# A change to a kernel

A Trainium2 kernel in raw Bass. Each change is traced through the code before it is run; then its result is given, and at the end why.

## The inputs

From the reference program:

~~~python
kernel_name = 'mk_flamingo_gated_d1_seqx_r8_33b8e8'
~~~

The reference program's inputs, by name, type and shape:

~~~text
x: float32 [32, 128, 128]
ctx_1024: float32 [32, 128, 128]
g_xattn: float32 [1]
g_ffn: float32 [1]
L0_xattn_w_out: float32 [128, 128]
L0_xattn_b_out: float32 [128]
L0_ffn_Wg: float32 [128, 8]
L0_ffn_W1: float32 [8, 128, 512]
L0_ffn_b1: float32 [8, 512]
L0_ffn_W2: float32 [8, 512, 128]
L0_ffn_b2: float32 [8, 128]
~~~

## The kernel

This version passes the check below. Parts that the changes do not touch are left out, as marked.

~~~python
from contextlib import ExitStack
import concourse.bass as bass
from concourse import mybir
F32 = mybir.dt.float32
BF16 = mybir.dt.bfloat16
I32 = mybir.dt.int32
U32 = mybir.dt.uint32
ALU = mybir.AluOpType
ACT = mybir.ActivationFunctionType
AX = mybir.AxisListType
P = 128
HD = 8
LN_EPS = 1e-5
GATE_EPS = 1e-9
def flamingo_layer(nc, x, ctx, g_xattn, g_ffn, w_out, b_out, Wg, W1, b1, W2, b2, out):
    B, S, D = x.shape
    E = Wg.shape[1]
    FF = W1.shape[2]
    T = B * S
    K = 2
    CAP = 2 * K * T // E
    H = D // HD
# ... lines 23 to 28 stand in the diff
    REGION = 2 * T + P
    PAD_ROW = E * REGION
    NT = 72
    assert NT % 4 == 0 and NT * P > K * T + (E - 1) * (P - 1) and S == P and D == P
    ROW = D + 1
    NZ = K * T // (4 * P)
    assert NZ == 3 * 5 + 1
    CH = 4
    CHUNKS = (0, 2, 8, 14, 20, 26, B)
    NC = B // CH
    xs_dram = nc.dram_tensor("expert_rows", [PAD_ROW + P, ROW], F32, kind="Internal").ap()
    y_dram = nc.dram_tensor("choice_rows", [K * T, D], F32, kind="Internal").ap()
    with ExitStack() as es:
        def sb(name, shape, dt=F32):
            return es.enter_context(nc.sbuf_tensor(name, shape, dt))
# ... lines 44 to 52 stand in the diff
        ident_b = sb("ident_b", [P, P], BF16)
        row_i = sb("row_i", [P, J], I32)
        row_head = sb("row_head", [P, J], I32)
        lane_i = sb("lane_i", [P, J], I32)
        lane_low = sb("lane_low", [P, J], I32)
        head_mask = sb("head_mask", [P, J])
        pick = sb("pick", [P, J, P], BF16)
        before = sb("before", [P, 2, P], BF16)
        every = sb("every", [P, 2, P], BF16)
        neg_half = sb("neg_half", [P, 1])
        iota8 = sb("iota8", [P, 8])
        ids = sb("ids", [P, B, 2], I32)
        carry0 = sb("carry0", [P, 2 * E])
        zeros = sb("zeros", [P, 512])
        pad = sb("pad", [P, ROW])
        wout_sb = sb("wout_sb", [P, D])
        wout_p = sb("wout_p", [P, D])
        woutT = sb("woutT", [P, D])
        bias_out = sb("bias_out", [P, D])
        gates = sb("gates", [P, 2])
        tanh_g = sb("tanh_g", [P, 2])
        wg_sb = sb("wg_sb", [P, E])
        ED = FF + D + NF
        ex_sb = sb("ex_sb", [P, E, ED])
        w2_sb = sb("w2_sb", [P, E * NF * D])
        b1_rows = sb("b1_rows", [E * NF, P])
        x_all = sb("x_all", [P, B * D])
        ctx_all = sb("ctx_all", [P, B * D])
        st1 = sb("st1", [P, 2, 6])
        mv1 = sb("mv1", [P, 2, 2])
        ve1 = sb("ve1", [P, 2])
        rstd1 = sb("rstd1", [P, 2])
        st2 = sb("st2", [P, 2, 6])
        mv2 = sb("mv2", [P, 2, 2])
        ve2 = sb("ve2", [P, 2])
        rstd2 = sb("rstd2", [P, 2])
        xn = sb("xn", [P, 2, D])
        kT = sb("kT", [P, KQ, P])
        qT = sb("qT", [P, KQ, J, P])
        values = sb("values", [P, 2, 2, 2, G, 32])
        negmax = sb("negmax", [P, 2, G, 32], BF16)
        mT = sb("mT", [P, 2, P], BF16)
        probs = sb("probs", [P, 2, G, J * P])
        oS = sb("oS", [P, 2, 2 * P])
# ... lines 97 to 103 stand in the diff
        chosen = sb("chosen", [P, 2, 2, E], BF16)
# ... lines 105 to 111 stand in the diff
        gsum = sb("gsum", [P, B])
        gden = sb("gden", [P, B])
        gden2 = sb("gden2", [P, B])
        gw = sb("gw", [P, 2, B])
        grec = sb("grec", [P, B])
        n_first = sb("n_first", [1, E])
# ... lines 118 to 120 left out
        nt_i = sb("nt_i", [1, E], I32)
        nt_sh = sb("nt_sh", [1, E], I32)
        nt_f = sb("nt_f", [1, E])
        pair_i = sb("pair_i", [1, E, E], I32)
        earlier = sb("earlier", [1, E, E])
# ... lines 126 to 140 left out
        expert_tab = sb("expert_tab", [1, NT], I32)
        row_tab = sb("row_tab", [1, NT], I32)
        pad_tab = sb("pad_tab", [1, E], I32)
        xt = sb("xt", [P, 4, ROW])
        dest = sb("dest", [P, 4, 1], U32)
        xtT = sb("xtT", [P, 2, P])
        ex_cur = sb("ex_cur", [P, 4, ED])
        hT = sb("hT", [P, 2, NF, P])
        y_s = sb("y_s", [P, 4, D])
# ... lines 150 to 164 stand in the diff
        x_loaded = [sem(f"x_loaded{k}") for k in range(len(CHUNKS) - 1)]
        ctx_loaded = [sem(f"ctx_loaded{k}") for k in range(len(CHUNKS) - 1)]
        wout_ordered = sem("wout_ordered")
        tanh_done, woutT_psum, b1T_psum, prep_done = sem("tanh_done"), sem("woutT_psum"), sem("b1T_psum"), sem("prep_done")
        zeroed = sem("zeroed")
        row_done, negmax_clear = sem("row_done"), sem("negmax_clear")
        ln1_stats, ln1_aggr, ln1_var, ln1_rstd, xn_ready = sem("ln1_stats"), sem("ln1_aggr"), sem("ln1_var"), sem("ln1_rstd"), sem("xn_ready")
        xb_done = sem("xb_done")
        qkT_psum, qkT_ready, values_ready = sem("qkT_psum"), sem("qkT_ready"), sem("values_ready")
        oS_ready, oT_psum, attn_ready, attnT_psum = sem("oS_ready"), sem("oT_psum"), sem("attn_ready"), sem("attnT_psum")
        s_ready, max_done, m_psum, mT_ready = sem("s_ready"), sem("max_done"), sem("m_psum"), sem("mT_ready")
        e_ready, exp_done, o_ready = sem("e_ready"), sem("exp_done"), sem("o_ready")
        rsum_done, aT_ready, proj_ready = sem("rsum_done"), sem("aT_ready"), sem("proj_ready")
        x1_done, ln2_stats, ln2_aggr, ln2_var, ln2_rstd = sem("x1_done"), sem("ln2_stats"), sem("ln2_aggr"), sem("ln2_var"), sem("ln2_rstd")
        xn2_ready, xn2T_psum, xn2T_ready = sem("xn2_ready"), sem("xn2T_psum"), sem("xn2T_ready")
        logit_ready, lg_done, chosen_done = sem("logit_ready"), sem("lg_done"), sem("chosen_done")
# ... lines 181 to 187 stand in the diff
        xt_loaded = [sem(f"xt_loaded{v}") for v in range(4)]
        xt_psum, xtT_ready, ex_ready, dest_ready = sem("xt_psum"), sem("xtT_ready"), sem("ex_ready"), sem("dest_ready")
        h_psum, hT_ready, y_psum = sem("h_psum"), sem("hT_ready"), sem("y_psum")
        y_ready = [sem(f"y_ready{v}") for v in range(4)]
        y_out = [sem(f"y_out{v}") for v in range(4)]
        yc_loaded = [sem(f"yc_loaded{k}") for k in range(NC)]
        fin_step, fin_done = sem("fin_step"), sem("fin_done")
        stored = sem("stored")
        def at(s, scale=1, plus=0):
            return s * scale + plus
        def wait(eng, semaphore, value):
            if isinstance(value, int) and value < 1:
                return
            eng.wait_ge(semaphore, value)
        def wait_alone(eng, semaphore, value):
            eng.wait_ge(const_done, 1)
            eng.wait_ge(semaphore, value)
        def cols(s, width=P):
# ... lines 206 to 219 stand in the diff
        def tiles(eng, early, front, back):
            NI = NT // 4
            def turn(i, v, ahead):
                for part, k in ((early, 2), (front, 1), (back, 0)):
                    if v + k < 4 or ahead:
                        part(i + (v + k) // 4, (v + k) % 4)
# ... lines 226 to 230 left out
            with eng.Fori(1, NI - 1) as i:
# ... lines 232 to 237 left out
        def _(sp):
# ... lines 239 to 242 left out
            def load_sequences(k):
                part = slice(CHUNKS[k], CHUNKS[k + 1])
                sp.dma_start(xa[:, part, :], xv[:, part, :]).then_inc(x_loaded[k], 16)
                sp.dma_start(ca[:, part, :], cv[:, part, :]).then_inc(ctx_loaded[k], 16)
# ... lines 247 to 251 left out
            sp.dma_start(b1_rows[:, :], b1.rearrange("e (c f) -> (e c) f", c=NF)).then_inc(w_loaded, 16)
            sp.dma_start(wg_sb[:, :], Wg).then_inc(w_loaded, 16)
# ... lines 254 to 256 left out
            w2v = W2.rearrange("e (c f) d -> f e c d", c=NF)
            w2s = w2_sb[:, :].rearrange("p (e c d) -> p e c d", e=E, c=NF)
            zrows = y_dram[0:K * T, :].rearrange("(k p r) d -> k p (r d)", p=P, r=4)
            def side_transfer(k):
                pair = slice(k // 2 * 2, k // 2 * 2 + 2)
                if k < E and k % 2 == 0:
                    sp.dma_start(ex_sb[:, pair, 0:FF], w1v[:, pair, :]).then_inc(moe_loaded, 16)
                elif k < E:
                    sp.dma_start(w2s[:, pair], w2v[:, pair]).then_inc(moe_loaded, 16)
                elif k == E:
                    sp.dma_start(ex_sb[:, :, FF:FF + D], b2.partition_broadcast(P)).then_inc(moe_loaded, 16)
# ... lines 268 to 274 stand in the diff
            pipeline(step)
            write_pads(sp, range(0, E, 2))
            sp.dma_start(xs_dram[PAD_ROW:PAD_ROW + P, :], pad[:, :]).then_inc(pads_out, 16)
            sp.wait_ge(table_done, 1)
            first_rows = [sp.value_load(row_tab[0:1, v:v + 1], min_val=0, max_val=PAD_ROW) for v in range(4)]
            sp.wait_ge(pads_out, 16 * (E + 1))
            for v in range(4):
                sp.dma_start(xt[:, v, :], xs_dram[bass.ds(first_rows[v], P), :]).then_inc(xt_loaded[v], 16)
            def load_tile(i, v):
                t = i * 4 + v
                wait(sp, xt_psum, t - 3)
                wait(sp, dest_ready, t - 3)
                r = sp.value_load(row_tab[0:1, bass.ds(t, 1)], min_val=0, max_val=PAD_ROW)
                sp.dma_start(xt[:, v, :], xs_dram[bass.ds(r, P), :]).then_inc(xt_loaded[v], 16)
# ... lines 289 to 303 left out
        def _(pool):
            nc.gpsimd.iota(col_i[:, :], [[1, P]], base=0, channel_multiplier=0)
            nc.gpsimd.iota(diff_i[:, :], [[1, P]], base=0, channel_multiplier=-1)
            nc.gpsimd.iota(ids[:, :, :], [[P, B], [T, 2]], base=0, channel_multiplier=1)
            nc.gpsimd.iota(row_i[:, :], [[0, J]], base=0, channel_multiplier=1)
            nc.gpsimd.iota(lane_i[:, :], [[-1, J]], base=P, channel_multiplier=1)
            nc.gpsimd.memset(negmax[:, :, :, :], 0.0).then_inc(negmax_clear, 1)
            nc.gpsimd.iota(pair_i[:, :, :], [[-1, E], [1, E]], base=0, channel_multiplier=0)
            nc.gpsimd.iota(tile_i[:, :], [[1, NT]], base=0, channel_multiplier=0, allow_small_or_imprecise_dtypes=True)
            nc.gpsimd.iota(pad[:, D:D + 1].bitcast(I32), [[0, 1]], base=K * T, channel_multiplier=1)
            nc.gpsimd.memset(pad[:, 0:D], 0.0)
            nc.gpsimd.memset(every[:, 0, :], 1.0)
            nc.gpsimd.memset(every[:, 1, :], -1.0)
            nc.gpsimd.memset(neg_half[:, :], -0.5)
            for t in (carry[:, 1, :], carry0[:, :]):
                last = nc.gpsimd.iota(t.rearrange("p (k e) -> p k e", k=2), [[-1, 2], [REGION, E]], base=MID, channel_multiplier=0,
                                      allow_small_or_imprecise_dtypes=True)
            last.then_inc(iota_done, 1)
            for j in range(2):
# ... lines 323 to 335 stand in the diff
                    nc.gpsimd.tensor_tensor(rstd1[:, n % 2:n % 2 + 1], ve1[:, n % 2:n % 2 + 1], neg_half[:, :],
                                            ALU.pow).then_inc(ln1_rstd, 1)
                if b is not None:
                    if b == 0:
                        pool.wait_ge(pool_const, 1)
                    if chunk_due(b) is not None:
                        pool.wait_ge(ctx_loaded[chunk_due(b)], 16)
                    wait(pool, o_ready, at(b, 1, -1))
                    by_strip = ctx_all[:, cols(b)].rearrange("p (g s j d) -> p s g j d", g=G, s=2, j=2)
                    for j in range(2):
                        last = nc.gpsimd.tensor_copy(values[:, b % 2, :, j, :, 16 * j:16 * j + HD], by_strip[:, :, :, j, :])
                    last.then_inc(values_ready, 1)
                if a is not None:
                    if a == 0:
                        pool.wait_ge(prep_done, 3)
                    pool.wait_ge(xn_ready, at(a, 1, 1))
                    if d is not None:
                        pool.wait_ge(slot_done, at(d, 1, 1))
                        pool.wait_ge(ids_done, at(d, 1, 1))
                    nc.gpsimd.tensor_tensor(x_all[:, cols(a)], x_all[:, cols(a)], bias_out[:, :], ALU.add).then_inc(xb_done, 1)
                if d is not None:
# ... lines 357 to 366 stand in the diff
            with pool.Fori(1, NT // 4 + 1) as i:
                for v in range(4):
                    wait_alone(pool, y_ready[v], i)
                    nc.gpsimd.indirect_dma_start(y_dram, bass.IndirectOffsetOnAxis(ap=dest[:, v, :], axis=0), y_s[:, v, :],
                                                 None, bounds_check=last_row, oob_is_err=False).then_inc(y_out[v], 16)
        @block.scalar
# ... lines 373 to 415 stand in the diff
            nc.scalar.activation(texp[:, :, :], tdiff[:, :, :], ACT.Exp).then_inc(gexp_done, 1)
            def gelu(i, v):
                t = i * 4 + v
                act.wait_ge(h_psum, t + 1)
                wait(act, y_psum, t - 1)
                for c in range(NF):
                    last = nc.scalar.activation(hT[:, v % 2, c, :], H_BANK[v % 2][:, c * P:c * P + P], ACT.Gelu,
                                                bias=ex_cur[:, v, FF + D + c:FF + D + c + 1])
                last.then_inc(hT_ready, 1)
            for v in range(4):
                gelu(0, v)
            with act.Fori(1, NT // 4) as i:
                for v in range(4):
                    gelu(i, v)
        @block.tensor
        def _(pe):
# ... lines 432 to 441 stand in the diff
                    pe.wait_ge(qkT_ready, at(m, 1, 1))
                    wait(pe, max_done, at(m, 2, h))
                    for j in range(J):
                        for g in (2 * h, 2 * h + 1):
                            strip = slice(32 * g, 32 * g + 32)
# ... lines 447 to 532 stand in the diff
            def early(i, v):
                t = i * 4 + v
                pe.wait_ge(xt_loaded[v], i * 16 + 16)
                wait(pe, xtT_ready, t - 1)
                nc.tensor.transpose(X_BANK[v % 2][:, 0:P], xt[:, v, 0:D], ident[:, :]).then_inc(xt_psum, 1)
            def front(i, v):
# ... lines 539 to 541 left out
                wait(pe, hT_ready, t - 1)
                for c in range(NF):
                    last = nc.tensor.matmul(H_BANK[v % 2][:, c * P:c * P + P], ex_cur[:, v, c * P:c * P + P],
                                            xtT[:, v % 2, :], start=True, stop=True)
                last.then_inc(h_psum, 1)
            def back(i, v):
# ... lines 548 to 552 left out
                else:
                    wait(pe, y_ready[v + 2], i)
                for c in range(NF):
                    last = nc.tensor.matmul(Y_BANK[v % 2][:, 0:D], hT[:, v % 2, c, :],
                                            w2_sb[:, bass.ds(e * (NF * D) + c * D, D)], start=(c == 0), stop=(c == NF - 1))
                last.then_inc(y_psum, 1)
            tiles(pe, early, front, back)
        @block.vector
        def _(dve):
# ... lines 562 to 568 left out
            V.tensor_scalar(ident[:, :], diff_i[:, :], 0.0, None, ALU.is_equal)
            V.tensor_scalar(ident_b[:, :], diff_i[:, :], 0.0, None, ALU.is_equal)
            V.tensor_scalar(before[:, 0, :], diff_i[:, :], 0.0, None, ALU.is_gt)
            V.tensor_scalar(before[:, 1, :], diff_i[:, :], 0.0, -1.0, ALU.is_gt, ALU.mult)
            V.tensor_copy(iota8[:, :], col_i[:, 0:8])
# ... lines 574 to 577 left out
            V.tensor_tensor(head_mask[:, :], row_head[:, :], col_i[:, 0:J], ALU.is_equal)
            V.tensor_scalar(pick[:, :, :], lane_low[:, :].unsqueeze(2).to_broadcast([P, J, P]), 0.0, None, ALU.is_equal).then_inc(const_done, 1)
            dve.wait_ge(const_done, 1)
            dve.wait_ge(negmax_clear, 1)
            dve.wait_ge(tanh_done, 1)
            dve.wait_ge(w_loaded, 64)
# ... lines 584 to 598 stand in the diff
                    dve.wait_ge(s_ready, at(m, 2, h + 1))
                    if h == 0:
                        wait(dve, m_psum, at(m, 1, -1))
# ... lines 602 to 634 stand in the diff
                    V.tensor_scalar(xn[:, n % 2, :], x_all[:, cols(n)], mv1[:, n % 2, 0:1],
# ... lines 636 to 666 stand in the diff
            last_carry = carry[0:1, (B - 1) % 2, :]
            V.tensor_tensor(placed[:, 0:E], last_carry[:, 0:E], carry0[0:1, 0:E], ALU.subtract)
            link(V.tensor_tensor(placed[:, E:2 * E], carry0[0:1, E:2 * E], last_carry[:, E:2 * E], ALU.subtract))
            link(V.tensor_scalar(n_first[:, :], placed[:, 0:E], float(CAP), None, ALU.min))
            link(V.tensor_scalar(n_room[:, :], n_first[:, :], -1.0, float(CAP), ALU.mult, ALU.add))
            link(V.tensor_tensor(n_second[:, :], placed[:, E:2 * E], n_room[:, :], ALU.min))
            link(V.tensor_tensor(n_kept[:, :], n_first[:, :], n_second[:, :], ALU.add))
            link(V.tensor_tensor(r_start[:, :], carry0[0:1, 0:E], n_second[:, :], ALU.subtract))
            V.tensor_tensor(pad_tab[:, :], r_start[:, :], n_kept[:, :], ALU.add).then_inc(pad_tab_done, 1)
            link(V.tensor_scalar(nt_i[:, :], n_kept[:, :], float(P - 1), None, ALU.add))
            link(V.tensor_scalar(nt_sh[:, :], nt_i[:, :], 7, None, ALU.logical_shift_right))
            link(V.tensor_copy(nt_f[:, :], nt_sh[:, :]))
            link(V.tensor_tensor(t_mul[:, :, :], earlier[:, :, :], nt_f[:, :].unsqueeze(1).to_broadcast([1, E, E]), ALU.mult))
            link(V.tensor_reduce(t_first[:, :], t_mul[:, :, :], AX.X, ALU.add))
            link(V.tensor_tensor(t_end[:, :], t_first[:, :], nt_f[:, :], ALU.add))
# ... lines 682 to 694 left out
            V.tensor_scalar(row_tab[:, :], tile_r4[:, :], float(PAD_ROW), None, ALU.add).then_inc(table_done, 1)
            dve.wait_ge(moe_loaded, 16 * 9)
            def early(i, v):
                t = i * 4 + v
                e = dve.value_load(expert_tab[0:1, bass.ds(t, 1)], min_val=0, max_val=E - 1)
                wait(dve, y_ready[v], i)
                wait(dve, hT_ready, t - 3)
                V.tensor_copy(ex_cur[:, v, :], ex_sb[:, bass.ds(e, 1), :].rearrange("p e f -> p (e f)")).then_inc(ex_ready, 1)
                wait(dve, xt_loaded[v], i * 16 + 16)
                wait(dve, y_out[v], i * 16)
                V.tensor_copy(dest[:, v, :], xt[:, v, D:D + 1].bitcast(U32)).then_inc(dest_ready, 1)
                dve.wait_ge(xt_psum, t + 1)
                V.tensor_copy(xtT[:, v % 2, :], X_BANK[v % 2][:, 0:P]).then_inc(xtT_ready, 1)
            def back(i, v):
                t = i * 4 + v
                dve.wait_ge(y_psum, t + 1)
                V.tensor_tensor(y_s[:, v, :], Y_BANK[v % 2][:, 0:D], ex_cur[:, v, FF:FF + D], ALU.add).then_inc(y_ready[v], 1)
# ... lines 712 to 719 left out
            for k in range(NC):
                dve.wait_ge(yc_loaded[k], 16 * K)
                for s in range(CH * k, CH * k + CH):
                    xv = x_all[:, s * D:s * D + D]
                    V.scalar_tensor_tensor(out=xv, in0=yc[:, 0, s, :], scalar=gw[:, 0, s:s + 1], in1=xv, op0=ALU.mult, op1=ALU.add).then_inc(fin_step, 1)
                    dve.wait_ge(fin_step, s + 1)
                    V.scalar_tensor_tensor(out=xv, in0=yc[:, 1, s, :], scalar=gw[:, 1, s:s + 1], in1=xv, op0=ALU.mult, op1=ALU.add).then_inc(fin_done, 1)
# ... lines 727 to 744 left out
~~~

## The check

Each version is built for the chip and then run in the instruction-level simulator with its race detector on. The run must end, and the outputs must be finite and agree with the reference within bounds. A version can fail by a data race, a semaphore race, a deadlock, NaN or inf, wrong values, a read of memory that it has not written, or a refusal by the build. The simulator fills memory that was never written with NaN and refuses most reads of bytes that still belong to an earlier tile.

## Change 1, to the kernel above

~~~diff
--- before.py
+++ after.py
@@ -23,6 +23,7 @@
     G = 4
     J = H // G
     KQ = 3
+    NX = 8
     SCALE = 1.0 / float(D) ** 0.5
     NF = FF // P
     MID = T
@@ -44,9 +45,11 @@
         def sem(name):
             return es.enter_context(nc.semaphore(name))
         S_ALL = es.enter_context(nc.psum_tensor("max_scores", [P, 1024], F32))
-        E_ALL = es.enter_context(nc.psum_tensor("main_scores", [P, 1024], F32))
-        bank = [S_ALL[:, 0:512], S_ALL[:, 512:1024], E_ALL[:, 0:512], E_ALL[:, 512:1024]]
-        bank += [es.enter_context(nc.psum_tensor(f"bank{i}", [P, 512], F32)) for i in range(4, 8)]
+        E_ALL = es.enter_context(nc.psum_tensor("main_scores", [P, 2048], F32))
+        M0 = es.enter_context(nc.psum_tensor("mixed0", [P, 512], F32))
+        M1 = es.enter_context(nc.psum_tensor("mixed1", [P, 512], F32))
+        S_BANK = [S_ALL[:, 512 * i:512 * i + 512] for i in range(2)]
+        E_BANK = [E_ALL[:, 512 * i:512 * i + 512] for i in range(4)]
         col_i = sb("col_i", [P, P], I32)
         diff_i = sb("diff_i", [P, P], I32)
         ident = sb("ident", [P, P])
@@ -97,7 +100,7 @@
         rsum = sb("rsum", [P, 2, H])
         attn = sb("attn", [P, 2, D])
         aT = sb("aT", [P, 2, P])
-        xrow = sb("xrow", [P, 4, 2, ROW])
+        xrow = sb("xrow", [P, NX, 2, ROW])
         xn2T = sb("xn2T", [P, 2, P])
         lg = sb("lg", [P, 2, E])
         topi = sb("topi", [P, 2, 8], U32)
@@ -105,7 +108,7 @@
         carry = sb("carry", [P, 2, 2 * E])
         place = sb("place", [P, 2, E])
         place2 = sb("place2", [P, 2, E])
-        slot_i = sb("slot_i", [P, 4, 2], U32)
+        slot_i = sb("slot_i", [P, NX, 2], U32)
         top_all = sb("top_all", [P, B, 8])
         tdiff = sb("tdiff", [P, B, 8])
         texp = sb("texp", [P, B, 8])
@@ -150,15 +153,13 @@
         yc = sb("yc", [P, K, B, D])
         kT_high = kT[:, :, :].rearrange("p u k -> p (u k)").bitcast(BF16).rearrange("p (u k two) -> p u k two", u=KQ, two=2)[:, :, :, 1]
         qT_high = qT[:, :, :, :].rearrange("p u j q -> p (u j q)").bitcast(BF16).rearrange("p (u j q two) -> p u j q two", u=KQ, j=J, two=2)[:, :, :, :, 1]
-        S_BANK, E_BANK = bank[0:2], bank[2:4]
-        TA = bank[4]
-        TB = bank[5]
-        O_BANK = bank[6]
-        R_BANK = bank[7]
-        PROJ, A_T = O_BANK[:, 256:256 + D], O_BANK[:, 384:384 + P]
-        O_T = TA[:, 2 * P:4 * P].rearrange("p (x k) -> p x k", k=16)
-        TB_max = TB[:, 256:256 + P // 2].bitcast(BF16)
-        X_BANK, H_BANK, Y_BANK = bank[0:2], bank[2:4], bank[4:6]
+        QK_T = M0[:, 0:2 * P]
+        PLACE, CARRY = M0[:, 0:2 * E], M0[:, 2 * E:4 * E]
+        O_T = M0[:, 2 * P:4 * P].rearrange("p (x k) -> p x k", k=16)
+        O_ALL = M1[:, 0:2 * P]
+        A_T, X_T, MAX_T = M1[:, 0:P], M1[:, P:2 * P], M1[:, 256:256 + P // 2].bitcast(BF16)
+        PROJ, LOGIT = M1[:, 320:320 + D], M1[:, 448:448 + E]
+        X_BANK, H_BANK, Y_BANK = S_BANK, E_BANK[0:2], E_BANK[2:4]
         iota_done, const_done, chain = sem("iota_done"), sem("const_done"), sem("chain")
         pool_const = sem("pool_const")
         gate_loaded, w_loaded, moe_loaded = sem("gate_loaded"), sem("w_loaded"), sem("moe_loaded")
@@ -181,7 +182,7 @@
         top_max, top_idx = sem("top_max"), sem("top_idx")
         cum_ready, slot_done = sem("cum_ready"), sem("slot_done")
         place_done, carry_done, picked, ids_done = sem("place_done"), sem("carry_done"), sem("picked"), sem("ids_done")
-        row_out = [sem(f"row_out{u}") for u in range(4)]
+        row_out = [sem(f"row_out{u}") for u in range(NX)]
         gexp_ready, gexp_done = sem("gexp_ready"), sem("gexp_done")
         pad_tab_done = sem("pad_tab_done")
         table_done, pads_out = sem("table_done"), sem("pads_out")
@@ -206,14 +207,16 @@
             return slice(s * width, s * width + width)
         def chunk_due(s):
             return CHUNKS.index(s) if s in CHUNKS[:-1] else None
+        N_AT, A_AT, M_AT, B_AT, P_AT, Q_AT, C_AT, R_AT, K_AT, D_AT = 1, 0, -1, -2, -3, -4, -5, -6, -7, -8
         def pipeline(step):
-            BEHIND = (1, 0, -1, -2, -3, -4, -5, -6, -7)
-            for t in range(-1, B - min(BEHIND)):
-                step(*[t + k if 0 <= t + k < B else None for k in BEHIND])
+            for t in range(-N_AT, B - D_AT):
+                step(t, *[t + k if 0 <= t + k < B else None for k in (N_AT, A_AT, M_AT, B_AT, P_AT, Q_AT, C_AT, R_AT, K_AT, D_AT)])
+        def gone(t, stage):
+            return max(0, min(B, t + stage))
         def write_pads(eng, experts):
             eng.wait_ge(pad_tab_done, 1)
-            for u in range(4):
-                eng.wait_ge(row_out[u], 32 * (B // 4))
+            for u in range(NX):
+                eng.wait_ge(row_out[u], 32 * (B // NX))
             for e in experts:
                 r = eng.value_load(pad_tab[0:1, e:e + 1], min_val=0, max_val=PAD_ROW)
                 eng.dma_start(xs_dram[bass.ds(r, P), :], pad[:, :]).then_inc(pads_out, 16)
@@ -268,7 +271,7 @@
                 elif k <= E + NZ:
                     sp.dma_start(zrows[k - E - 1], zeros[:, :]).then_inc(zeroed, 16)
             sp.wait_ge(pool_const, 1)
-            def step(n, a, m, b, p, q, c, r, d):
+            def step(t, n, a, m, b, p, q, c, r, k, d):
                 if a is not None and a >= 2:
                     sp.wait_ge(qkT_ready, a)
                     side_transfer(a - 2)
@@ -323,13 +326,13 @@
                 nc.gpsimd.memset(values[:, :, :, j, :, 16 * (1 - j):16 * (2 - j)], 0.0)
                 nc.gpsimd.memset(values[:, :, :, j, :, 16 * j + HD:16 * j + 16], 1.0)
             nc.gpsimd.memset(zeros[:, :], 0.0).then_inc(pool_const, 1)
-            def step(n, a, m, b, p, q, c, r, d):
+            def step(t, n, a, m, b, p, q, c, r, k, d):
                 if c is not None:
                     pool.wait_ge(ln2_var, at(c, 1, 1))
                     nc.gpsimd.tensor_tensor(rstd2[:, c % 2:c % 2 + 1], ve2[:, c % 2:c % 2 + 1], neg_half[:, :],
                                             ALU.pow).then_inc(ln2_rstd, 1)
-                    wait(pool, row_out[c % 4], c // 4 * 32)
-                    nc.gpsimd.tensor_copy(xrow[:, c % 4, :, D:D + 1].bitcast(I32),
+                    wait(pool, row_out[c % NX], c // NX * 32)
+                    nc.gpsimd.tensor_copy(xrow[:, c % NX, :, D:D + 1].bitcast(I32),
                                           ids[:, c:c + 1, :].rearrange("p b k -> p (b k)").unsqueeze(2)).then_inc(ids_done, 1)
                 if n is not None:
                     pool.wait_ge(ln1_var, at(n, 1, 1))
@@ -357,10 +360,10 @@
                     if a is None:
                         pool.wait_ge(slot_done, at(d, 1, 1))
                         pool.wait_ge(ids_done, at(d, 1, 1))
-                    for k in range(2):
+                    for i in range(2):
                         nc.gpsimd.indirect_dma_start(
-                            xs_dram, bass.IndirectOffsetOnAxis(ap=slot_i[:, d % 4, k:k + 1], axis=0),
-                            xrow[:, d % 4, k, :], None).then_inc(row_out[d % 4], 16)
+                            xs_dram, bass.IndirectOffsetOnAxis(ap=slot_i[:, d % NX, i:i + 1], axis=0),
+                            xrow[:, d % NX, i, :], None).then_inc(row_out[d % NX], 16)
             pipeline(step)
             pool.wait_ge(zeroed, 16 * NZ)
             last_row = pool.snap(K * T - 1)
@@ -373,43 +376,46 @@
         def _(act):
             act.wait_ge(gate_loaded, 32)
             nc.scalar.activation(tanh_g[:, :], gates[:, :], ACT.Tanh).then_inc(tanh_done, 1)
-            def step(n, a, m, b, p, q, c, r, d):
+            def step(t, n, a, m, b, p, q, c, r, k, d):
+                if b is not None:
+                    act.wait_ge(m_psum, at(b, 1, 1))
+                    wait(act, attnT_psum, gone(t + 1, C_AT))
+                    wait(act, xn2T_psum, gone(t + 1, R_AT))
+                    wait(act, e_ready, at(b, G, -G))
+                    nc.scalar.copy(mT[:, b % 2, :], MAX_T).then_inc(mT_ready, 1)
                 if c is not None:
                     act.wait_ge(attnT_psum, at(c, 1, 1))
+                    wait(act, xn2T_psum, gone(t + 1, R_AT))
                     wait(act, proj_ready, at(c, 1, -1))
                     nc.scalar.copy(aT[:, c % 2, :], A_T).then_inc(aT_ready, 1)
                 if r is not None:
                     act.wait_ge(xn2T_psum, at(r, 1, 1))
                     wait(act, logit_ready, at(r, 1, -1))
-                    nc.scalar.copy(xn2T[:, r % 2, :], TB[:, P:2 * P]).then_inc(xn2T_ready, 1)
+                    nc.scalar.copy(xn2T[:, r % 2, :], X_T).then_inc(xn2T_ready, 1)
+                if a is not None:
+                    if a == 0:
+                        act.wait_ge(const_done, 1)
+                    act.wait_ge(qkT_psum, at(a, 1, 1))
+                    wait(act, e_ready, at(a, G, -2 * G))
+                    nc.scalar.copy(kT[:, a % KQ, :], QK_T[:, P:2 * P])
+                    for j in range(J):
+                        last = nc.scalar.activation(qT[:, a % KQ, j, :], QK_T[:, 0:P], ACT.Copy, scale=head_mask[:, j:j + 1])
+                    last.then_inc(qkT_ready, 1)
                 def exp(g):
                     if b is None:
                         return
                     act.wait_ge(e_ready, at(b, G, g + 1))
                     if g == 0:
                         wait(act, o_ready, at(b, 1, -1))
-                    nc.scalar.activation(probs[:, b % 2, g, :], E_BANK[g % 2], ACT.Exp, scale=SCALE).then_inc(exp_done, 1)
+                    nc.scalar.activation(probs[:, b % 2, g, :], E_BANK[g], ACT.Exp, scale=SCALE).then_inc(exp_done, 1)
                 exp(0)
                 exp(1)
-                if a is not None:
-                    if a == 0:
-                        act.wait_ge(const_done, 1)
-                    act.wait_ge(qkT_psum, at(a, 1, 1))
-                    wait(act, e_ready, at(a, G, -2 * G))
-                    nc.scalar.copy(kT[:, a % KQ, :], TA[:, P:2 * P])
-                    for j in range(J):
-                        last = nc.scalar.activation(qT[:, a % KQ, j, :], TA[:, 0:P], ACT.Copy, scale=head_mask[:, j:j + 1])
-                    last.then_inc(qkT_ready, 1)
                 exp(2)
-                exp(3)
                 if p is not None:
                     act.wait_ge(o_ready, at(p, 1, 1))
                     wait(act, oT_psum, at(p, 1, -1))
-                    nc.scalar.copy(oS[:, p % 2, :], O_BANK[:, 0:2 * P]).then_inc(oS_ready, 1)
-                if m is not None:
-                    act.wait_ge(m_psum, at(m, 1, 1))
-                    wait(act, e_ready, at(m, G, -G))
-                    nc.scalar.copy(mT[:, m % 2, :], TB_max).then_inc(mT_ready, 1)
+                    nc.scalar.copy(oS[:, p % 2, :], O_ALL).then_inc(oS_ready, 1)
+                exp(3)
             pipeline(step)
             write_pads(act, range(1, E, 2))
             act.wait_ge(gexp_ready, 1)
@@ -432,10 +438,10 @@
             pe.wait_ge(const_done, 1)
             pe.wait_ge(w_loaded, 64)
             pe.wait_ge(wout_ordered, 1)
-            nc.tensor.transpose(TA[:, 0:P], wout_p[:, :], ident[:, :]).then_inc(woutT_psum, 1)
-            nc.tensor.transpose(TB[:, 0:E * NF], b1_rows[:, :], ident[0:E * NF, 0:E * NF]).then_inc(b1T_psum, 1)
+            nc.tensor.transpose(M0[:, 0:P], wout_p[:, :], ident[:, :]).then_inc(woutT_psum, 1)
+            nc.tensor.transpose(M1[:, 0:E * NF], b1_rows[:, :], ident[0:E * NF, 0:E * NF]).then_inc(b1T_psum, 1)
             pe.wait_ge(prep_done, 3)
-            def step(n, a, m, b, p, q, c, r, d):
+            def step(t, n, a, m, b, p, q, c, r, k, d):
                 def max_scores(h):
                     if m is None:
                         return
@@ -447,86 +453,80 @@
                             last = nc.tensor.matmul(S_BANK[g % 2][:, j * P:j * P + P], qT_high[strip, m % KQ, j, :],
                                                     kT_high[strip, m % KQ, :], start=True, stop=True)
                     last.then_inc(s_ready, 1)
-                def main_scores(h):
-                    if b is None:
-                        return
+                max_scores(0)
+                wait(pe, oS_ready, gone(t, P_AT))
+                wait(pe, x1_done, gone(t, C_AT))
+                wait(pe, lg_done, gone(t, R_AT))
+                if b is not None:
+                    pe.wait_ge(max_done, at(b, 2, 2))
+                    nc.tensor.transpose(MAX_T, negmax[:, b % 2, :, :].rearrange("p g j -> p (g j)"), ident_b[:, :]).then_inc(m_psum, 1)
+                if c is not None:
+                    pe.wait_ge(attn_ready, at(c, 1, 1))
+                    nc.tensor.transpose(A_T, attn[:, c % 2, :], ident[:, :]).then_inc(attnT_psum, 1)
+                if r is not None:
+                    pe.wait_ge(xn2_ready, at(r, 1, 1))
+                    nc.tensor.transpose(X_T, xrow[:, r % NX, 0, 0:D], ident[:, :]).then_inc(xn2T_psum, 1)
+                if a is not None:
+                    if chunk_due(a) is not None:
+                        pe.wait_ge(ctx_loaded[chunk_due(a)], 16)
+                    wait(pe, attn_ready, gone(t, Q_AT))
+                    wait(pe, carry_done, gone(t, K_AT))
+                    wait(pe, qkT_ready, at(a))
+                    pe.wait_ge(xn_ready, at(a, 1, 1))
+                    nc.tensor.transpose(QK_T[:, 0:P], xn[:, a % 2, :], ident[:, :])
+                    nc.tensor.transpose(QK_T[:, P:2 * P], ctx_all[:, cols(a)], ident[:, :]).then_inc(qkT_psum, 1)
+                if b is not None:
+                    wait(pe, exp_done, at(b, G))
                     pe.wait_ge(mT_ready, at(b, 1, 1))
-                    wait(pe, exp_done, at(b, G, 2 * h))
-                    for g in (2 * h, 2 * h + 1):
+                    for g in range(G):
                         strip = slice(32 * g, 32 * g + 32)
-                        nc.tensor.matmul(E_BANK[g % 2], kT[strip, b % KQ, :], qT[strip, b % KQ, :, :].rearrange("p j q -> p (j q)"),
+                        nc.tensor.matmul(E_BANK[g], kT[strip, b % KQ, :], qT[strip, b % KQ, :, :].rearrange("p j q -> p (j q)"),
                                          start=True, stop=False, skip_group_check=True)
                     for j in range(J):
-                        for g in (2 * h, 2 * h + 1):
+                        for g in range(G):
                             strip = slice(32 * g, 32 * g + 32)
-                            last = nc.tensor.matmul(E_BANK[g % 2][:, j * P:j * P + P], pick[strip, j, :], mT[strip, b % 2, :],
+                            last = nc.tensor.matmul(E_BANK[g][:, j * P:j * P + P], pick[strip, j, :], mT[strip, b % 2, :],
                                                     start=False, stop=(j == J - 1), skip_group_check=True)
                             if j == J - 1:
                                 last.then_inc(e_ready, 1)
-                def sums(h2):
-                    if p is None:
-                        return
-                    if h2 == 0:
-                        pe.wait_ge(exp_done, at(p, G, G))
-                        pe.wait_ge(values_ready, at(p, 1, 1))
-                        if c is not None:
-                            pe.wait_ge(x1_done, at(c, 1, 1))
-                        wait(pe, oS_ready, at(p))
-                    for j in range(2):
-                        head = (2 * h2 + j) * P
-                        for g in range(G):
-                            last = nc.tensor.matmul(O_BANK[32 * g:32 * g + 32, h2 * P:h2 * P + P], values[:, p % 2, h2, j, g, :],
-                                                    probs[:, p % 2, g, head:head + P],
-                                                    start=(j == 0), stop=(j == 1), skip_group_check=True)
-                    if h2 == 1:
-                        last.then_inc(o_ready, 1)
+                if c is not None or r is not None:
+                    wait(pe, mT_ready, gone(t + 1, B_AT))
+                    wait(pe, aT_ready, gone(t + 1, C_AT))
+                    wait(pe, xn2T_ready, gone(t + 1, R_AT))
                 if c is not None:
-                    pe.wait_ge(attn_ready, at(c, 1, 1))
-                    pe.wait_ge(oS_ready, B if q is None else at(q, 1, 1))
-                    nc.tensor.transpose(A_T, attn[:, c % 2, :], ident[:, :]).then_inc(attnT_psum, 1)
-                if r is not None:
-                    pe.wait_ge(xn2_ready, at(r, 1, 1))
-                    pe.wait_ge(mT_ready, B if b is None else at(b, 1, 1))
-                    nc.tensor.transpose(TB[:, P:2 * P], xrow[:, r % 4, 0, 0:D], ident[:, :]).then_inc(xn2T_psum, 1)
-                if a is not None:
-                    if chunk_due(a) is not None:
-                        pe.wait_ge(ctx_loaded[chunk_due(a)], 16)
-                    pe.wait_ge(xn_ready, at(a, 1, 1))
-                    wait(pe, qkT_ready, at(a))
-                    nc.tensor.transpose(TA[:, 0:P], xn[:, a % 2, :], ident[:, :])
-                    nc.tensor.transpose(TA[:, P:2 * P], ctx_all[:, cols(a)], ident[:, :]).then_inc(qkT_psum, 1)
-                main_scores(0)
-                max_scores(0)
-                if c is not None:
-                    pe.wait_ge(aT_ready, at(c, 1, 1))
                     nc.tensor.matmul(PROJ, aT[:, c % 2, :], woutT[:, :], start=True, stop=True).then_inc(proj_ready, 1)
                 if r is not None:
-                    pe.wait_ge(xn2T_ready, at(r, 1, 1))
-                    wait(pe, slot_done, at(r))
-                    nc.tensor.matmul(R_BANK[:, 0:E], xn2T[:, r % 2, :], wg_sb[:, :], start=True, stop=True).then_inc(logit_ready, 1)
+                    nc.tensor.matmul(LOGIT, xn2T[:, r % 2, :], wg_sb[:, :], start=True, stop=True).then_inc(logit_ready, 1)
                 max_scores(1)
-                main_scores(1)
+                if q is not None or k is not None:
+                    wait(pe, qkT_ready, gone(t + 1, A_AT))
                 if q is not None:
                     pe.wait_ge(oS_ready, at(q, 1, 1))
-                    pe.wait_ge(qkT_ready, B if a is None else at(a, 1, 1))
-                    wait(pe, attn_ready, at(q))
                     for h2 in range(2):
-                        last = nc.tensor.transpose(TA[:, (2 + h2) * P:(3 + h2) * P], oS[:, q % 2, h2 * P:h2 * P + P], ident[:, :])
+                        last = nc.tensor.transpose(M0[:, (2 + h2) * P:(3 + h2) * P], oS[:, q % 2, h2 * P:h2 * P + P], ident[:, :])
                     last.then_inc(oT_psum, 1)
-                sums(0)
-                sums(1)
-                if r is not None:
-                    pe.wait_ge(chosen_done, at(r, 1, 1))
-                    pe.wait_ge(lg_done, at(r, 1, 1))
-                    for k in range(2):
-                        nc.tensor.matmul(R_BANK[:, 64 + k * E:64 + k * E + E], before[:, k, :], chosen[:, r % 2, k, :], start=True, stop=True)
-                        last = nc.tensor.matmul(R_BANK[:, 96 + k * E:96 + k * E + E], every[:, k, :], chosen[:, r % 2, k, :], start=True, stop=True)
+                if k is not None:
+                    pe.wait_ge(chosen_done, at(k, 1, 1))
+                    wait(pe, attn_ready, gone(t, Q_AT))
+                    wait(pe, carry_done, at(k))
+                    for i in range(2):
+                        nc.tensor.matmul(PLACE[:, i * E:i * E + E], before[:, i, :], chosen[:, k % 2, i, :], start=True, stop=True)
+                        last = nc.tensor.matmul(CARRY[:, i * E:i * E + E], every[:, i, :], chosen[:, k % 2, i, :], start=True, stop=True)
                     last.then_inc(cum_ready, 1)
-                if m is not None:
-                    pe.wait_ge(max_done, at(m, 2, 2))
-                    if r is not None:
-                        pe.wait_ge(xn2T_ready, at(r, 1, 1))
-                    nc.tensor.transpose(TB_max, negmax[:, m % 2, :, :].rearrange("p g j -> p (g j)"), ident_b[:, :]).then_inc(m_psum, 1)
+                if p is not None:
+                    pe.wait_ge(exp_done, at(p, G, G))
+                    pe.wait_ge(values_ready, at(p, 1, 1))
+                    wait(pe, mT_ready, gone(t + 1, B_AT))
+                    wait(pe, x1_done, gone(t + 1, C_AT))
+                    wait(pe, lg_done, gone(t + 1, R_AT))
+                    for h2 in range(2):
+                        for j in range(2):
+                            head = (2 * h2 + j) * P
+                            for g in range(G):
+                                last = nc.tensor.matmul(O_ALL[32 * g:32 * g + 32, h2 * P:h2 * P + P], values[:, p % 2, h2, j, g, :],
+                                                        probs[:, p % 2, g, head:head + P],
+                                                        start=(j == 0), stop=(j == 1), skip_group_check=True)
+                    last.then_inc(o_ready, 1)
             pipeline(step)
             pe.wait_ge(table_done, 1)
             pe.wait_ge(moe_loaded, 16 * 9)
@@ -584,15 +584,15 @@
             V.tensor_copy(wout_p[:, :].rearrange("p (s g k) -> p s g k", s=2, g=G),
                           wout_sb[:, :].rearrange("p (g s k) -> p s g k", s=2, g=G)).then_inc(wout_ordered, 1)
             dve.wait_ge(woutT_psum, 1)
-            V.tensor_scalar(woutT[:, :], TA[:, 0:P], tanh_g[:, 0:1], None, ALU.mult).then_inc(prep_done, 1)
+            V.tensor_scalar(woutT[:, :], M0[:, 0:P], tanh_g[:, 0:1], None, ALU.mult).then_inc(prep_done, 1)
             V.tensor_scalar(bias_out[:, :], bias_out[:, :], tanh_g[:, 0:1], None, ALU.mult).then_inc(prep_done, 1)
             dve.wait_ge(b1T_psum, 1)
-            V.tensor_copy(ex_sb[:, :, FF + D:ED], TB[:, 0:E * NF].rearrange("p (e c) -> p e c", e=E)).then_inc(prep_done, 1)
+            V.tensor_copy(ex_sb[:, :, FF + D:ED], M1[:, 0:E * NF].rearrange("p (e c) -> p e c", e=E)).then_inc(prep_done, 1)
             def ln_aggr(mv, st, ve, u, aggr_sem, count, var_sem):
                 V.bn_aggr(mv[:, u, :], st[:, u, :]).then_inc(aggr_sem, 1)
                 dve.wait_ge(aggr_sem, count)
                 V.tensor_scalar(ve[:, u:u + 1], mv[:, u, 1:2], LN_EPS, None, ALU.add).then_inc(var_sem, 1)
-            def step(n, a, m, b, p, q, c, r, d):
+            def step(t, n, a, m, b, p, q, c, r, k, d):
                 def maximum(h):
                     if m is None:
                         return
@@ -602,33 +602,33 @@
                     V.tensor_reduce(negmax[:, m % 2, 2 * h:2 * h + 2, 0:J], S_ALL[:, :].rearrange("p (g j k) -> p g j k", g=2, j=J),
                                     AX.X, ALU.max, negate=True).then_inc(max_done, 1)
                 maximum(0)
-                if c is not None:
-                    dve.wait_ge(proj_ready, at(c, 1, 1))
-                    dve.wait_ge(xb_done, at(c, 1, 1))
-                    V.tensor_tensor(x_all[:, cols(c)], PROJ, x_all[:, cols(c)], ALU.add).then_inc(x1_done, 1)
                 if n is not None:
                     if chunk_due(n) is not None:
                         dve.wait_ge(x_loaded[chunk_due(n)], 16)
                     V.bn_stats(st1[:, n % 2, :], x_all[:, cols(n)]).then_inc(ln1_stats, 1)
+                    wait_alone(dve, ln1_stats, at(n, 1, 1))
+                    ln_aggr(mv1, st1, ve1, n % 2, ln1_aggr, at(n, 1, 1), ln1_var)
+                if c is not None:
+                    dve.wait_ge(proj_ready, at(c, 1, 1))
+                    wait(dve, logit_ready, gone(t + 1, R_AT))
+                    dve.wait_ge(xb_done, at(c, 1, 1))
+                    V.tensor_tensor(x_all[:, cols(c)], PROJ, x_all[:, cols(c)], ALU.add).then_inc(x1_done, 1)
+                if r is not None:
+                    dve.wait_ge(logit_ready, at(r, 1, 1))
+                    V.tensor_copy(lg[:, r % 2, :], LOGIT).then_inc(lg_done, 1)
                 if c is not None:
                     dve.wait_ge(x1_done, at(c, 1, 1))
                     V.bn_stats(st2[:, c % 2, :], x_all[:, cols(c)]).then_inc(ln2_stats, 1)
-                if n is not None:
-                    wait_alone(dve, ln1_stats, at(n, 1, 1))
-                    ln_aggr(mv1, st1, ve1, n % 2, ln1_aggr, at(n, 1, 1), ln1_var)
+                if r is not None:
+                    wait_alone(dve, lg_done, at(r, 1, 1))
+                    V.max(top_all[:, r, :], lg[:, r % 2, :]).then_inc(top_max, 1)
+                maximum(1)
                 if c is not None:
                     wait_alone(dve, ln2_stats, at(c, 1, 1))
                     ln_aggr(mv2, st2, ve2, c % 2, ln2_aggr, at(c, 1, 1), ln2_var)
                 if r is not None:
-                    u = r % 2
-                    dve.wait_ge(logit_ready, at(r, 1, 1))
-                    V.tensor_copy(lg[:, u, :], R_BANK[:, 0:E]).then_inc(lg_done, 1)
-                    wait_alone(dve, lg_done, at(r, 1, 1))
-                    V.max(top_all[:, r, :], lg[:, u, :]).then_inc(top_max, 1)
-                maximum(1)
-                if r is not None:
                     wait_alone(dve, top_max, at(r, 1, 1))
-                    V.max_index(topi[:, u, :], top_all[:, r, :], lg[:, u, :]).then_inc(top_idx, 1)
+                    V.max_index(topi[:, r % 2, :], top_all[:, r, :], lg[:, r % 2, :]).then_inc(top_idx, 1)
                 if n is not None:
                     dve.wait_ge(ln1_rstd, at(n, 1, 1))
                     wait(dve, qkT_psum, at(n, 1, -1))
@@ -636,31 +636,32 @@
                                     rstd1[:, n % 2:n % 2 + 1], ALU.subtract, ALU.mult).then_inc(xn_ready, 1)
                 if r is not None:
                     dve.wait_ge(top_idx, at(r, 1, 1))
-                    V.tensor_tensor(chosen[:, u, :, :], iota8[:, :].unsqueeze(1).to_broadcast([P, 2, E]),
-                                    topi[:, u, 0:2].unsqueeze(2).to_broadcast([P, 2, E]), ALU.is_equal).then_inc(chosen_done, 1)
-                if c is not None:
-                    wait(dve, row_out[c % 4], c // 4 * 32)
-                    dve.wait_ge(ln2_rstd, at(c, 1, 1))
-                    V.tensor_scalar(xrow[:, c % 4, :, 0:D], x_all[:, cols(c)].unsqueeze(1).to_broadcast([P, 2, D]),
-                                    mv2[:, c % 2, 0:1], rstd2[:, c % 2:c % 2 + 1], ALU.subtract, ALU.mult).then_inc(xn2_ready, 1)
+                    V.tensor_tensor(chosen[:, r % 2, :, :], iota8[:, :].unsqueeze(1).to_broadcast([P, 2, E]),
+                                    topi[:, r % 2, 0:2].unsqueeze(2).to_broadcast([P, 2, E]), ALU.is_equal).then_inc(chosen_done, 1)
                 if q is not None:
                     dve.wait_ge(oT_psum, at(q, 1, 1))
+                    wait(dve, cum_ready, gone(t + 1, K_AT))
                     V.reciprocal(rsum[:, q % 2, :], O_T[:, :, HD]).then_inc(rsum_done, 1)
                     dve.wait_ge(rsum_done, at(q, 1, 1))
                     wait(dve, attnT_psum, at(q, 1, -1))
                     V.tensor_tensor(attn[:, q % 2, :].rearrange("p (x k) -> p x k", k=HD), O_T[:, :, 0:HD],
                                     rsum[:, q % 2, :].unsqueeze(2).to_broadcast([P, H, HD]), ALU.mult).then_inc(attn_ready, 1)
-                if r is not None:
-                    dve.wait_ge(cum_ready, at(r, 1, 1))
-                    wait(dve, carry_done, at(r))
-                    V.tensor_tensor(place[:, :, :].rearrange("p k e -> p (k e)"), R_BANK[:, 64:64 + 2 * E], carry[:, 1 - u, :], ALU.add).then_inc(place_done, 1)
-                    V.tensor_tensor(carry[:, u, :], R_BANK[:, 96:96 + 2 * E], carry[:, 1 - u, :], ALU.add).then_inc(carry_done, 1)
-                    dve.wait_ge(place_done, at(r, 1, 1))
-                    V.tensor_tensor(place2[:, :, :], place[:, :, :], chosen[:, u, :, :], ALU.mult).then_inc(picked, 1)
-                    dve.wait_ge(picked, at(r, 1, 1))
-                    wait(dve, row_out[r % 4], r // 4 * 32)
+                if c is not None:
+                    wait(dve, row_out[c % NX], c // NX * 32)
+                    dve.wait_ge(ln2_rstd, at(c, 1, 1))
+                    V.tensor_scalar(xrow[:, c % NX, :, 0:D], x_all[:, cols(c)].unsqueeze(1).to_broadcast([P, 2, D]),
+                                    mv2[:, c % 2, 0:1], rstd2[:, c % 2:c % 2 + 1], ALU.subtract, ALU.mult).then_inc(xn2_ready, 1)
+                if k is not None:
+                    dve.wait_ge(cum_ready, at(k, 1, 1))
+                    wait(dve, carry_done, at(k))
+                    V.tensor_tensor(place[:, :, :].rearrange("p k e -> p (k e)"), PLACE, carry[:, 1 - k % 2, :], ALU.add).then_inc(place_done, 1)
+                    V.tensor_tensor(carry[:, k % 2, :], CARRY, carry[:, 1 - k % 2, :], ALU.add).then_inc(carry_done, 1)
+                    dve.wait_ge(place_done, at(k, 1, 1))
+                    V.tensor_tensor(place2[:, :, :], place[:, :, :], chosen[:, k % 2, :, :], ALU.mult).then_inc(picked, 1)
+                    dve.wait_ge(picked, at(k, 1, 1))
+                    wait(dve, row_out[k % NX], k // NX * 32)
                     with nc.allow_low_precision("one number that isn't zero, a whole one"):
-                        V.tensor_reduce(slot_i[:, r % 4, :], place2[:, :, :], AX.X, ALU.add).then_inc(slot_done, 1)
+                        V.tensor_reduce(slot_i[:, k % NX, :], place2[:, :, :], AX.X, ALU.add).then_inc(slot_done, 1)
             pipeline(step)
             V.tensor_tensor(tdiff[:, :, :], top_all[:, :, :], top_all[:, :, 0:1].to_broadcast([P, B, 8]), ALU.subtract).then_inc(gexp_ready, 1)
             dve.wait_ge(carry_done, B)
~~~

### Trace

1. The hunks, in order.
- `NX = 8` is added. PSUM becomes `S_ALL` (2 banks), `E_ALL` (4), `M0` and `M1`.
- `xrow`, `slot_i` and `row_out` go from 4 slots to `NX`.
- The views `QK_T`, `PLACE`, `CARRY` and `O_T` lie in M0. `O_ALL`, `A_T`, `X_T`, `MAX_T`, `PROJ` and `LOGIT` lie in M1.
- `pipeline` passes `t` and a new stage `k` (t-7), and `d` moves to t-8. `gone(t, stage)` and the `write_pads` counts are new.
- SP and Pool change signature and slot indices.
- ACT is reordered: mT (now stage b), aT, xn2T, qkT, exps, oS.
- PE is rewritten, including the M0 and M1 waits.
- DVE prep reads M0 and M1; the DVE step is reordered, with placement moved to stage k.

2. Space and constants. PSUM takes 2+4+1+1 = 8 banks, exactly what exists. The ids `[[P, B], [T, 2]]` and NZ = 16 with K = 2 give T = 4096, S = 128 and B = 32. `B // NX` is 4, so each `row_out[u]` ends at 128, which `32 * (B // NX)` expects. `xrow` grows 4·2·129·4 = 4128 bytes per partition, a small growth. M1 columns: A_T 0–127, X_T 128–255, MAX_T 256–319, PROJ 320–447, LOGIT from 448 with E = 8. They are disjoint except against O_ALL 0–255, which shares MAX_T's bank but not its columns.

3. Slot rings. Does DVE overwrite `xrow[c % 8]` before its scatter lands? At c = 8 the wait is `row_out[0] >= 32`, both DMAs of d = 0. `slot_i` for k = 8 has the same wait. Pool's `d` at step t needs `slot_done >= t-7`, produced by DVE's k = t-8 at step t-1. Closed.

4. E banks. All four are written after `exp_done >= 4b`, every exp of earlier sequences. `exp(g)` reads `E_BANK[g]` after e_ready 4b+g+1. `mT[b % 2]` waits for e_ready 4(b-1), which covers b-2. `kT[a % 3]` waits for 4(a-2), covering a-3. All are reused safely.

5. M1, middle step t = 16 (b 14, p 13, c 11, r 10). PE first waits oS_ready 13, x1_done 11 and lg_done 10, all earlier readers. It writes MAX_T, A_T and X_T. ACT reads MAX_T only after `attnT_psum >= 12` and `xn2T_psum >= 11`, so PE is no longer writing. PE then waits for mT_ready 15, aT_ready 12 and xn2T_ready 11 before PROJ and LOGIT. DVE reads PROJ after logit_ready 11. The sums wait for x1_done 12 and lg_done 11. At t = 3, where c and r are None, the sums still wait for mT_ready 2. M1 is ordered, tail included, because none of these waits depends on `a`.

6. Is there a cycle? PE step t wants `carry_done >= t-7`, from DVE step t-1, which wants cum_ready from PE step t-1. PE's `max_scores(1)` wants maximum(0), first on DVE in that step. DVE's xn wants ln1_rstd; Pool handles c first, and ln2_var is issued on DVE before xn. ACT's first wait needs PE transposes that precede PE's mT wait. No cycle.

7. `chosen`. DVE writes parity r%2 at step t. Its former user, k = r-2, finished at step t-1 through cum_ready and place2. Safe.

8. M0, middle step t = 16. PE waits for `attn_ready >= 12` and `carry_done >= 9`, then writes QK_T. ACT reads it. O_T is written after qkT_ready 17, and PLACE/CARRY follow in the same step. DVE reads O_T only after `cum_ready >= 10`, and PE touches M0 no more that step. Both former DVE readers are covered, but the two waits stand under `if a is not None:`.

9. M0 in the tail, where a is None: t = 32 to 35, q = 28 to 31. Does anything hold the O_T transposes back from DVE's previous O_T read? At t = 33, q = 29; the c block waits `attn_ready >= 29`. That part closes.

10. Does anything hold them back from DVE's PLACE/CARRY read of step t-1? The q block waits only for `qkT_ready` 32 and `oS_ready` q+1. The k block's `wait(pe, carry_done, at(k))` comes after the O_T transposes. At t = 32, `max_scores(1)` waits for max_done 63, set by maximum(0) of step 32. DVE issues it behind the k = 24 reads of step 31, and the Trainium skill gives VectorE a strict FIFO queue, so that trip appears ordered.

11. At t = 33, m = 32 is out of range, so `max_scores` returns. The DVE facts PE has before writing O_T for q = 29 are x1_done 28, lg_done 27, max_done 64, attn_ready 29 and xn2_ready 28. All come from DVE step 32, from lines before its k block. DVE then reads `PLACE` and `CARRY` for k = 25. ACT cannot relay the order: oS_ready 30, mT_ready 32, aT_ready 29 and xn2T_ready 28 derive from PE work and those same DVE lines. `values_ready` is waited for later, in the sums.

12. So at t = 33 the PE write to M0 columns 256–511 and the DVE read of columns 0–31 are unordered. The bytes differ, but the bank and the quadrants are the same. The Trainium skill's PSUM page says different engines collide per bank and quadrant even at disjoint columns. t = 34 and 35 repeat it: k = 26 read against q = 30, and k = 27 against q = 31. In time the PE path still has a transpose, an ACT copy and two matmuls after xn2_ready, so actual overlap is unlikely, but no semaphore rules it out.

13. Tiles phase. X_BANK is S_ALL, and H and Y are in E_ALL. PE enters after table_done, and exp_done 128 was waited for by the sums of p = 31. Nothing new there.

14. Weighing. Slots, M1, E banks and progress all hold. The one gap is the M0 bank between DVE's stage-k reads and PE's O_T transposes at t = 33 to 35, once the guarded waits vanish. A detector that works from ordering should report a PSUM bank conflict; one needing real overlap could let it through. The forecast is a data race.

Verdict before the run: it fails with a data race (chance of passing: 36 in 100).

### Result

The version failed with a data race.

~~~text
PsumBankConflict: PSUM bank conflict (core 0): PE WRITE(mixed0) and the earlier DVE READ(mixed0) both use PSUM bank 6, partitions 0-31, and nothing orders them: the earlier instruction is DVE instruction #614 and engine PE is only synchronized with DVE instructions through #612.
Prior Instruction I-7312 : DVE TensorTensor out=[dt.float32@carry_set+16:[[32, 128], [1, 16]]] in=[dt.float32@mixed0_set+16:[[512, 128], [1, 16]], dt.float32@carry_set:[[32, 128], [1, 16]]] op=AluOpType.add  update:S[carry_done]++1
Current Instruction I-5016 :  PE Matmult wait:S[oS_ready]>=30 out=[dt.float32@mixed0_set+256:[[512, 128], [1, 128]]] in=[dt.float32@ident_set:[[128, 128], [1, 128]], dt.float32@oS_set+256:[[512, 128], [1, 128]]] start_tensor_calc=True stop_tensor_calc=True is_transpose=True tile_size=(128, 128) tile_position=(0, 0) 
~~~

## Trying a fix

Steps 10 to 12 found this. `oS_ready` >= 30 marks q = 29; `mixed0_set+256` is its first transpose, `carry_set+16` the k = 25 read, DVE #614, beyond PE's #612. The q block needs its own `carry_done` wait; `attn_ready` is already covered through the c block.

~~~diff
--- before.py
+++ after.py
@@ -502,4 +502,5 @@
                     wait(pe, qkT_ready, gone(t + 1, A_AT))
                 if q is not None:
+                    wait(pe, carry_done, gone(t, K_AT))
                     pe.wait_ge(oS_ready, at(q, 1, 1))
                     for h2 in range(2):
~~~

At t = 33 the new wait asks for `carry_done` >= 26, the k = 25 read of DVE's step 32; t = 34 and 35 follow alike. DVE reaches that count using only `cum_ready` from PE's previous step, so no cycle arises. Early steps give 0 and emit nothing; middle steps repeat an existing wait. The M1 tail recounts cleanly. What remains is a fault behind this one, in left-out lines or the final phase. Chance of passing: 88 in 100.

The patched version passed the check.

The run confirms that the added `carry_done` wait orders M0's tail well enough for the check to pass; no chip run was made. It cures the fault and keeps every part of the change. In middle steps it repeats the wait under `if a is not None:`. The forecast's "using only `cum_ready`" is wrong: DVE's step also waits, before those reads, for others such as `proj_ready`, `oT_psum` and Pool's `ln2_rstd`, all without a cycle. Moving both guarded waits out of that `if` is another place to mend.

## Why change 1 failed

M0 is one PSUM bank that holds both `PLACE`/`CARRY` and `O_T`. The rule is that of the Trainium skill's PSUM page: two engines must be kept apart by bank and quadrant, so different columns do not help. In the kernel before the change, placement read `R_BANK` and `O_T` lay in `TA`, two banks. The change puts both in one bank, and its only `carry_done` wait ahead of the `O_T` transposes stands under `if a is not None:`, so it is gone when stage `q` drains.

On a chip, accesses that overlap raise `PSUM_COLLISION`, by the PSUM page. Whether these two would overlap is a matter of timing, not run.

The trace in hindsight. Step 11 decided it, with the very pair reported. Steps 8 to 10 led there, and step 10's ordered trip at t = 32 agrees with the first report coming one trip later.

Step 12 undercounts: "a transpose, an ACT copy and two matmuls" omits the main scores at t = 33, where b = 31 still issues 4 + 16 = 20 matmuls. At t = 34 and 35 no main scores remain, but ACT copies both `aT` and `xn2T` there, so the words count one copy too few. This touches only the estimate of overlap. Step 1's list of the ACT order is also slightly off: the `oS` copy stands between `exp(2)` and `exp(3)`, not after all the exps; no later step rests on it.

The result settles step 14's doubt about the detector: it reported for want of ordering. The further pairs at t = 34 and 35 were not reported separately. The patched version covers them too, with `carry_done` 27 and 28.

To carry over. When a software-pipelined change puts several stages' views into one PSUM bank, rerun the drain trips and check that each stage still running is ordered without the waits inside the `if` of a stage that has already ended. Such a wait may stay there if another one covers it, as the c block covers `attn_ready` here. Disjoint columns do not excuse a missing order between two engines in the same bank and quadrant.
